# Pre-LN SiLU attention with a folded top-2 MoE: where the post-attention residual is stored, and how side work is interleaved into the attention slots

A Trainium2 kernel in Tile, reviewed for correctness before it was run.

## The reference

~~~python
import numpy as np
import jax
import jax.numpy as jnp
def _softmax(x, axis=-1):
    return jax.nn.softmax(x, axis=axis)
def _gelu(x):
    return jax.nn.gelu(x, approximate=True)
def _silu(x):
    return jax.nn.silu(x)
def _sigmoid(x):
    return jax.nn.sigmoid(x)
def _layernorm(x, axis=-1, eps=1e-05):
    m = jnp.mean(x, axis=axis, keepdims=True)
    v = jnp.var(x, axis=axis, keepdims=True)
    return (x - m) / jnp.sqrt(v + eps)
def _scatter_add(tgt, idx, src, axis=0):
    return tgt.at[idx].add(src)
def _segment_sum(src, seg, n):
    return jax.ops.segment_sum(src, seg, n)
kernel_name = 'mk_seq_preln_d1_jaxref_r8_1a4176'
def setup_inputs(seed: int=0):
    np.random.seed(seed)
    _w = jnp.asarray
    def _L0_attn_setup():
        import jax, jax.numpy as jnp
        import numpy as np
        NUM_HEADS = 8
        MAXLEN = 256
        NEG = -4294967295.0
        def silu(x):
            return x * jax.nn.sigmoid(x)
        key = jax.random.key(seed)
        ks = jax.random.split(key, 6)
        B, S, D = (4, 256, 128)
        std = 0.02
        return {'x': jax.random.normal(ks[0], (B, S, D), jnp.float32), 'Wq': jax.random.normal(ks[1], (D, D), jnp.float32) * std, 'Wk': jax.random.normal(ks[2], (D, D), jnp.float32) * std, 'Wv': jax.random.normal(ks[3], (D, D), jnp.float32) * std, 'Wu': jax.random.normal(ks[4], (D, D), jnp.float32) * std, 'rel_bias': jax.random.normal(ks[5], (2 * MAXLEN - 1, NUM_HEADS), jnp.float32) * std}
    _L0_attn_in = _L0_attn_setup()
    def _L0_ffn_setup():
        import jax, jax.numpy as jnp
        import numpy as np
        D_MODEL = 128
        HIDDEN = 512
        NUM_EXPERTS = 8
        TOP_K = 2
        key = jax.random.key(seed)
        k_x, k_g, k_in, k_out = jax.random.split(key, 4)
        bound_in = 1.0 / HIDDEN
        bound_out = 1.0 / D_MODEL
        x = jax.random.normal(k_x, (2, 256, D_MODEL), dtype=jnp.float32)
        w_gate = jax.random.uniform(k_g, (NUM_EXPERTS, D_MODEL), dtype=jnp.float32, minval=-D_MODEL ** (-0.5), maxval=D_MODEL ** (-0.5))
        w_in = jax.random.uniform(k_in, (NUM_EXPERTS, HIDDEN, D_MODEL), dtype=jnp.float32, minval=-bound_in, maxval=bound_in)
        w_out = jax.random.uniform(k_out, (NUM_EXPERTS, D_MODEL, HIDDEN), dtype=jnp.float32, minval=-bound_out, maxval=bound_out)
        return {'x': x, 'w_gate': w_gate, 'w_in': w_in, 'w_out': w_out}
    _L0_ffn_in = _L0_ffn_setup()
    _d = {'L0_attn_x': _L0_attn_in['x'], 'L0_attn_Wq': _L0_attn_in['Wq'], 'L0_attn_Wk': _L0_attn_in['Wk'], 'L0_attn_Wv': _L0_attn_in['Wv'], 'L0_attn_Wu': _L0_attn_in['Wu'], 'L0_attn_rel_bias': _L0_attn_in['rel_bias'], 'L0_ffn_w_gate': _L0_ffn_in['w_gate'], 'L0_ffn_w_in': _L0_ffn_in['w_in'], 'L0_ffn_w_out': _L0_ffn_in['w_out']}
    _x0 = _d['L0_attn_x']
    _d['L0_attn_x'] = jax.random.normal(jax.random.fold_in(jax.random.key(seed), 1), (4, 1024, 128), dtype=_x0.dtype)
    del _x0
    return _d
def reference(L0_attn_x, L0_attn_Wq, L0_attn_Wk, L0_attn_Wv, L0_attn_Wu, L0_attn_rel_bias, L0_ffn_w_gate, L0_ffn_w_in, L0_ffn_w_out):
    def _L0_attn_ref(x, Wq, Wk, Wv, Wu, rel_bias):
        import jax, jax.numpy as jnp
        import numpy as np
        NUM_HEADS = 8
        MAXLEN = 256
        NEG = -4294967295.0
        def silu(x):
            return x * jax.nn.sigmoid(x)
        B, S, D = x.shape
        H = NUM_HEADS
        hd = D // H
        Q = (x @ Wq).reshape(B, S, H, hd).transpose(0, 2, 1, 3)
        K = (x @ Wk).reshape(B, S, H, hd).transpose(0, 2, 1, 3)
        V = (x @ Wv).reshape(B, S, H, hd).transpose(0, 2, 1, 3)
        U = x @ Wu
        Q, K, V = (silu(Q), silu(K), silu(V))
        scores = jnp.einsum('bhsd,bhtd->bhst', Q, K)
        pos = jnp.arange(S)
        rel_idx = pos[:, None] - pos[None, :] + MAXLEN - 1
        bias = rel_bias[rel_idx]
        scores = scores + bias.transpose(2, 0, 1)[None]
        scores = scores / jnp.sqrt(jnp.asarray(hd, jnp.float32))
        causal = jnp.tril(jnp.ones((S, S), jnp.float32))
        scores = jnp.where(causal[None, None] == 0, NEG, scores)
        key_mask = jnp.sign(jnp.abs(K).sum(-1))
        scores = jnp.where(key_mask[:, :, None, :] == 0, NEG, scores)
        weights = silu(scores)
        attn = jnp.einsum('bhst,bhtd->bhsd', weights, V)
        attn = attn.transpose(0, 2, 1, 3).reshape(B, S, D)
        return attn * silu(U)
    def _L0_ffn_ref(x, w_gate, w_in, w_out):
        import jax, jax.numpy as jnp
        import numpy as np
        D_MODEL = 128
        HIDDEN = 512
        NUM_EXPERTS = 8
        TOP_K = 2
        B, S, D = x.shape
        E = w_in.shape[0]
        xt = x.reshape(-1, D)
        logits = (xt @ w_gate.T).astype(jnp.float32)
        top_logits, top_idx = jax.lax.top_k(logits, TOP_K)
        top_gates = jax.nn.softmax(top_logits, axis=-1).astype(x.dtype)
        gates = (jax.nn.one_hot(top_idx, E, dtype=x.dtype) * top_gates[..., None]).sum(axis=1)
        y = jnp.zeros_like(xt)
        for e in range(E):
            h = xt @ w_in[e].T
            y = y + gates[:, e:e + 1] * (h @ w_out[e].T)
        return y.reshape(B, S, D)
    x = L0_attn_x
    x = x + _L0_attn_ref(_layernorm(x, axis=-1), L0_attn_Wq, L0_attn_Wk, L0_attn_Wv, L0_attn_Wu, L0_attn_rel_bias)
    x = x + _L0_ffn_ref(_layernorm(x, axis=-1), L0_ffn_w_gate, L0_ffn_w_in, L0_ffn_w_out)
    return x
_drawn_inputs = setup_inputs
def setup_inputs(seed=0):
    import zlib
    import numpy as np
    out = dict(_drawn_inputs(seed))
    spreads = {}
    factors = {'L0_attn_Wq': 8.0,
     'L0_attn_Wk': 8.0,
     'L0_attn_Wv': 8.0,
     'L0_attn_Wu': 8.0,
     'L0_attn_rel_bias': 8.0,
     'L0_ffn_w_gate': 200.0,
     'L0_ffn_w_in': 200.0,
     'L0_ffn_w_out': 200.0}
    for name, (base, spread) in spreads.items():
        noise = np.random.default_rng([zlib.crc32(name.encode()), seed]).standard_normal(out[name].shape)
        drawn = base * np.exp(spread * noise) if base else spread * noise
        out[name] = jnp.asarray(drawn.astype(out[name].dtype))
    for name, factor in factors.items():
        out[name] = (out[name] * factor).astype(out[name].dtype)
    return out
~~~

## The kernel before

This version deadlocked:

~~~text
DeadlockException: Deadlock detected!
Tile x23_1463 (needed by I-2265, InstTensorTensor from kernel.py::354) is waiting for a slot of tag 'x2' of pool 'bpool' (bufs=2); all of that tag's slots are held by x21_404, x22_852.
If the tiles on a line above must be live at the same time, raise bufs= for their tag or give some of them another tag.
  line 553, in kernel: with tile.TileContext(nc) as tc:
~~~

~~~python
from contextlib import ExitStack
import concourse.bass as bass
import concourse.tile as tile
from concourse import mybir
from concourse.masks import make_identity
from concourse._compat import with_exitstack
F32 = mybir.dt.float32
BF16 = mybir.dt.bfloat16
AF = mybir.ActivationFunctionType
ALU = mybir.AluOpType
AX = mybir.AxisListType
PSUM = bass.MemoryType.PSUM
DRAM = bass.MemoryType.DRAM
P = 128
H = 8
HD = 16
NQ = 4
MAXLEN = 256
NEAR = 384
TAB = 512
SB = 512
TPB = SB // P
E = 8
HID = 512
EPS = 1e-5
NEG = -4294967295.0
SCALE = 1.0 / HD**0.5
OFF = -3.0e38
EULER = 2.718281828459045
@with_exitstack
def preln_silu_attention_moe(
    ctx: ExitStack,
    tc: tile.TileContext,
    x: bass.AP,
    wq: bass.AP,
    wk: bass.AP,
    wv: bass.AP,
    wu: bass.AP,
    rel_biasT: bass.AP,
    w_gateT: bass.AP,
    w_in: bass.AP,
    w_outT: bass.AP,
    out: bass.AP,
):
    nc = tc.nc
    B, S, D = x.shape
    NR = rel_biasT.shape[1]
    NT = S // P
    NB = S // SB
    NC = HID // P
    cpool = ctx.enter_context(tc.tile_pool(name="cpool", bufs=1))
    xpool = ctx.enter_context(tc.tile_pool(name="xpool", bufs=B))
    bpool = ctx.enter_context(tc.tile_pool(name="bpool", bufs=2))
    wpool = ctx.enter_context(tc.tile_pool(name="wpool", bufs=3))
    spool = ctx.enter_context(tc.tile_pool(name="spool", bufs=2))
    wload = ctx.enter_context(tc.tile_pool(name="wload", bufs=2))
    dpool = ctx.enter_context(tc.tile_pool(name="dram", bufs=1, space=DRAM))
    ps_s = ctx.enter_context(tc.tile_pool(name="ps_s", bufs=1, space=PSUM))
    ps_a = ctx.enter_context(tc.tile_pool(name="ps_a", bufs=1, space=PSUM))
    ps_m = ctx.enter_context(tc.tile_pool(name="ps_m", bufs=3, space=PSUM))
    def misc():
        return ps_m.tile([P, SB], F32, tag="misc", name="misc")
    xs = [xpool.tile([P, NT, D], F32, tag="x", name=f"x{b}") for b in range(B)]
    def load_x(b, blk):
        t0 = blk * TPB
        nc.sync.dma_start(
            xs[b][:, t0 : t0 + TPB, :],
            x[b, blk * SB : (blk + 1) * SB, :].rearrange("(i p) d -> p i d", p=P),
        )
    NPAD = MAXLEN - 1 + TAB
    rb = cpool.tile([H, NPAD], F32, tag="rb", name="rb")
    nc.sync.dma_start(rb[:, NPAD - NR :], rel_biasT)
    load_x(0, 0)
    wcat = cpool.tile([P, 4, D], F32, tag="wcat", name="wcat")
    for i, w in ((1, wk), (0, wq), (2, wv), (3, wu)):
        nc.scalar.dma_start(wcat[:, i, :], w)
    nc.vector.tensor_copy(
        rb[:, : NPAD - NR], rb[:, NPAD - NR : NPAD - NR + 1].to_broadcast([H, NPAD - NR])
    )
    ext = dpool.tile([H, NPAD], F32, tag="ext", name="ext")
    nc.sync.dma_start(ext[:, :], rb)
    load_x(0, 1)
    near = cpool.tile([P, 2, NQ, TAB], F32, tag="near", name="near")
    for par in range(2):
        nc.sync.dma_start(
            near[:, par, :, :],
            bass.AP(
                ext.tensor, ext.offset + par * NPAD, [[1, P], [2 * NPAD, NQ], [1, TAB]]
            ),
        )
    cfar = cpool.tile([P, H], F32, tag="cfar", name="cfar")
    nc.scalar.dma_start(
        cfar, bass.AP(rel_biasT.tensor, rel_biasT.offset, [[0, P], [NR, H]])
    )
    def near_of(k0, par, d0, n):
        a = near[:, par, k0, TAB - 1 - d0 : TAB - d0]
        return bass.AP(a.tensor, a.offset, [list(a.ap[0]), [TAB, 2], [-1, n]])
    wgT = cpool.tile([P, E], F32, tag="wgT", name="wgT")
    nc.scalar.dma_start(wgT, w_gateT)
    experts_in = []
    for e0 in range(0, E, 2):
        if e0 in (0, 4):
            load_x(1, e0 // 4)
        both = []
        for tag, w in (("w_in", w_in), ("w_out", w_outT)):
            t = wload.tile([P, 2, NC, D], F32, tag=tag, name=f"{tag}_{e0}")
            nc.sync.dma_start(t, w[e0 : e0 + 2].rearrange("e (c p) d -> p e c d", p=P))
            both.append(t)
        experts_in.append(both)
    for n in range(2 * NB, B * NB):
        load_x(n // NB, n % NB)
    ident = cpool.tile([P, P], F32, tag="ident", name="ident")
    make_identity(nc, ident)
    mhalf = cpool.tile([P, TPB], F32, tag="mhalf", name="mhalf")
    nc.gpsimd.memset(mhalf, -0.5)
    wk2 = cpool.tile([P, 2, D], F32, tag="wk2", name="wk2")
    nc.vector.memset(wk2, 0.0)
    for par in range(2):
        nc.vector.tensor_copy(
            wk2[:, par, :].rearrange("p (k q c) -> p k q c", k=NQ, q=2)[:, :, par, :],
            wcat[:, 1, :].rearrange("p (k q c) -> p k q c", k=NQ, q=2)[:, :, par, :],
        )
    vps = [cpool.tile([P, NT, 2, NQ, 2, HD], F32, tag=f"vp{i}", name=f"vp{i}") for i in range(2)]
    euler = cpool.tile([P, TPB], F32, tag="euler", name="euler")
    ones8 = cpool.tile([P, H], BF16, tag="ones8", name="ones8")
    rank = cpool.tile([P, TPB, E], F32, tag="rank", name="rank")
    def constants():
        nc.vector.memset(vps[0], 0.0)
        nc.vector.tensor_scalar(cfar, cfar, SCALE, None, ALU.mult)
        nc.gpsimd.memset(ones8, 1.0)
        nc.gpsimd.affine_select(
            out=ones8, in_=ones8, compare_op=ALU.is_ge, fill=0.0,
            base=0, pattern=[[-HD, H]], channel_multiplier=1,
        )
        nc.gpsimd.affine_select(
            out=ones8, in_=ones8, compare_op=ALU.is_ge, fill=0.0,
            base=HD - 1, pattern=[[HD, H]], channel_multiplier=-1,
        )
        for par in range(2):
            diag = near[:, par, :, TAB - P :]
            nc.gpsimd.affine_select(
                out=diag, in_=diag, compare_op=ALU.is_ge, fill=NEG,
                base=P - 1, pattern=[[0, NQ], [-1, P]], channel_multiplier=-1,
            )
        nc.gpsimd.memset(euler, EULER)
        nc.gpsimd.iota(
            rank, pattern=[[0, TPB], [-1, E]], base=E, channel_multiplier=0,
            allow_small_or_imprecise_dtypes=True,
        )
        nc.vector.memset(vps[1], 0.0)
    wfold = cpool.tile([P, E, D], F32, tag="wfold", name="wfold")
    LATER = True
    def fold():
        for e0, both in zip(range(0, E, 2), experts_in):
            for e in range(2):
                yield 0.9, 0.0, 0.27, not LATER
                pt = misc()
                for c in range(NC):
                    nc.tensor.matmul(
                        pt[:, :D], both[0][:, e, c, :], both[1][:, e, c, :],
                        start=(c == 0), stop=(c == NC - 1),
                    )
                nc.scalar.copy(wfold[:, e0 + e, :], pt[:, :D])
    def layernorm_T(src, dst, copy):
        yield 0.0, 1.1, 0.0, LATER
        st = spool.tile([P, TPB, 3], F32, tag="st", name="st")
        for i in range(0, TPB, 2):
            nc.vector.bn_stats(
                st[:, i : i + 2, :].rearrange("p i s -> p (i s)"),
                src[:, i : i + 2, :].rearrange("p i d -> p d i"),
            )
        rs = spool.tile([P, TPB], F32, tag="rs", name="rs")
        nc.vector.tensor_scalar(rs, st[:, :, 2], 1.0 / D, EPS, ALU.mult, ALU.add)
        nm = spool.tile([P, TPB], F32, tag="nm", name="nm")
        nc.vector.tensor_scalar(nm, st[:, :, 1], -1.0, None, ALU.mult)
        rstd = spool.tile([P, TPB], F32, tag="rstd", name="rstd")
        nc.gpsimd.tensor_tensor(rstd, rs, mhalf, ALU.pow)
        xn = spool.tile([P, TPB, D], F32, tag="xn", name="xn")
        for i in range(TPB):
            nc.gpsimd.tensor_scalar(
                xn[:, i, :], src[:, i, :], nm[:, i : i + 1], rstd[:, i : i + 1],
                ALU.add, ALU.mult,
            )
        yield 0.0, 0.0, 0.0, LATER
        on_act = copy == nc.scalar.copy
        yield 0.45, 0.0 if on_act else 0.69, 0.58 if on_act else 0.0, LATER
        pt = misc()
        for i in range(TPB):
            nc.tensor.transpose(pt[:, i * P : (i + 1) * P], xn[:, i, :], ident)
        copy(dst, pt)
    batches = {}
    def prepare(b, blk):
        if blk == 0:
            batches[b] = {
                "qT": bpool.tile([P, S], F32, tag="qT", name=f"qT{b}"),
                "kT": bpool.tile([P, 2, S], F32, tag="kT", name=f"kT{b}"),
                "vu": bpool.tile([P, NT, 2 * D], F32, tag="vu", name=f"vu{b}"),
                "x2": bpool.tile([P, NT, D], F32, tag="x2", name=f"x2{b}"),
                "vp": vps[b % 2],
            }
        qT, kT, vu, vp = (batches[b][n] for n in ("qT", "kT", "vu", "vp"))
        t0 = blk * TPB
        s0 = blk * SB
        xnT = spool.tile([P, SB], F32, tag="xnT", name="xnT")
        yield from layernorm_T(xs[b][:, t0 : t0 + TPB, :], xnT, nc.scalar.copy)
        for par in range(2):
            yield 0.86, 0.0, 0.6, par == 0
            pt = misc()
            nc.tensor.matmul(pt, wk2[:, par, :], xnT, start=True, stop=True)
            nc.scalar.activation(kT[:, par, s0 : s0 + SB], pt, AF.Silu)
        yield 0.86, 0.7, 0.6, not LATER
        pt = misc()
        nc.tensor.matmul(pt, wcat[:, 0, :], xnT, start=True, stop=True)
        nc.scalar.activation(qT[:, s0 : s0 + SB], pt, AF.Silu)
        nz = spool.tile([P, 2, SB], BF16, tag="nz", name="nz")
        nc.vector.tensor_scalar(nz, kT[:, :, s0 : s0 + SB], 0.0, None, ALU.not_equal)
        for i0 in range(0, TPB, 2):
            yield 0.9, 0.0, 0.6, i0 == 0
            pt = misc()
            for i in range(i0, i0 + 2):
                nc.tensor.matmul(
                    pt[:, (i - i0) * 2 * D : (i - i0 + 1) * 2 * D],
                    xnT[:, i * P : (i + 1) * P],
                    wcat[:, 2:, :].rearrange("p w d -> p (w d)"),
                    start=True, stop=True,
                )
            nc.scalar.activation(
                vu[:, t0 + i0 : t0 + i0 + 2, :].rearrange("p i d -> p (i d)"), pt, AF.Silu
            )
        yield 0.6, 0.19, 0.0, LATER
        pt = misc()
        for i in range(TPB):
            for par in range(2):
                nc.tensor.matmul(
                    pt[:, i * H : (i + 1) * H], nz[:, par, i * P : (i + 1) * P], ones8,
                    start=(par == 0), stop=(par == 1),
                )
        kmask = spool.tile([P, TPB, H], F32, tag="kmask", name="kmask")
        nc.vector.tensor_scalar(
            kmask.rearrange("p i h -> p (i h)"), pt[:, : TPB * H], 0.0, None, ALU.not_equal
        )
        for par in range(2):
            nc.gpsimd.tensor_tensor(
                vp[:, t0 : t0 + TPB, par, :, par, :],
                vu[:, t0 : t0 + TPB, :D].rearrange("p i (k q c) -> p i k q c", k=NQ, q=2)[
                    :, :, :, par, :
                ],
                kmask.rearrange("p i (k q) -> p i k q", q=2)[:, :, :, par]
                .unsqueeze(3)
                .to_broadcast([P, TPB, NQ, HD]),
                ALU.mult,
            )
    def attend(b, blk):
        qT, kT, vp = (batches[b][n] for n in ("qT", "kT", "vp"))
        q0 = blk * SB
        acc = ps_a.tile([P, SB], F32, tag="av", name="av")
        batches[b]["acc", blk] = acc
        def extent(j):
            lo = max(q0, j * P)
            n = q0 + SB - lo
            d0 = lo - j * P
            return lo, n, d0, n if d0 == 0 else max(0, min(n, NEAR - d0))
        def near_columns(unit):
            return sum(extent(j)[3] for _, j in unit)
        jd = blk * TPB
        by_parity = [
            [[(par, j)] for j in range(jd + 1)] + [[(par, jd + 1), (par, jd + 3)]]
            for par in range(2)
        ]
        units = by_parity[0] + by_parity[1] + [[(0, jd + 2), (1, jd + 2)]]
        far = [u for u in units if near_columns(u) < SB // 2]
        rest = [u for u in units if near_columns(u) >= SB // 2]
        units = []
        while far or rest:
            if far:
                units.append(far.pop(0))
            if rest:
                units.append(rest.pop(0))
        last = units[-1][-1]
        def scores(unit):
            ps = ps_s.tile([P, NQ, SB], F32, tag="sc", name="sc")
            w = wpool.tile([P, NQ, SB], F32, tag="w", name="w")
            parts = []
            c = 0
            for par, j in unit:
                lo, n, d0, nn = extent(j)
                for k in range(NQ):
                    nc.tensor.matmul(
                        ps[:, k, c : c + n],
                        kT[k * 32 : (k + 1) * 32, par, j * P : (j + 1) * P],
                        qT[k * 32 : (k + 1) * 32, lo : lo + n],
                        start=True, stop=True,
                    )
                parts.append((par, j, c, n, d0, nn))
                c += n
            for k0 in range(0, NQ, 2):
                c1 = 0
                for par, j, c, n, d0, nn in parts:
                    if nn:
                        nc.vector.tensor_tensor(
                            w[:, k0 : k0 + 2, c : c + nn],
                            ps[:, k0 : k0 + 2, c : c + nn],
                            near_of(k0, par, d0, nn),
                            ALU.add,
                        )
                        c1 = c + nn
                if c1:
                    nc.scalar.activation(
                        w[:, k0 : k0 + 2, :c1], w[:, k0 : k0 + 2, :c1], AF.Silu, scale=SCALE
                    )
                for par, j, c, n, d0, nn in parts:
                    if nn < n:
                        for k in range(k0, k0 + 2):
                            h = 2 * k + par
                            nc.scalar.activation(
                                w[:, k, c + nn : c + n], ps[:, k, c + nn : c + n], AF.Silu,
                                bias=cfar[:, h : h + 1], scale=SCALE,
                            )
            return parts, w
        def weigh(parts, w):
            for par, j, c, n, _, _ in parts:
                for k in range(NQ):
                    nc.tensor.matmul(
                        acc[k * 32 : (k + 1) * 32, SB - n :],
                        vp[:, j, par, k, :, :].rearrange("p q c -> p (q c)"),
                        w[:, k, c : c + n],
                        start=((par, j) == (0, 0)), stop=((par, j) == last),
                    )
        def load(unit):
            dve = act = 0.0
            for _, j in unit:
                _, n, _, nn = extent(j)
                if nn:
                    dve += 2 * (0.16 + 0.00208 * nn)
                    act += 2 * (0.1 + 0.0019 * nn)
                if nn < n:
                    act += 4 * (0.12 + 0.00095 * (n - nn))
            return dve, act
        return units, scores, weigh, load
    def finish(b, blk, then):
        vu, x2, acc = (batches[b][n] for n in ("vu", "x2", ("acc", blk)))
        t0 = blk * TPB
        yield 0.0, 0.0, 0.59, not LATER
        av_sb = spool.tile([P, SB], F32, tag="av_sb", name="av_sb")
        nc.scalar.copy(av_sb, acc)
        yield 0.45, 0.69, 0.0, LATER
        pt = misc()
        for i in range(TPB):
            nc.tensor.transpose(pt[:, i * P : (i + 1) * P], av_sb[:, i * P : (i + 1) * P], ident)
        at = spool.tile([P, TPB, D], F32, tag="at", name="at")
        nc.vector.tensor_tensor(
            at, pt.rearrange("p (i d) -> p i d", d=D), vu[:, t0 : t0 + TPB, D:], ALU.mult
        )
        nc.gpsimd.tensor_tensor(
            x2[:, t0 : t0 + TPB, :], at, xs[b][:, t0 : t0 + TPB, :], ALU.add
        )
        after.add(then)
    def experts(b, blk):
        x2 = batches[b]["x2"]
        t0 = blk * TPB
        xT = spool.tile([P, SB], F32, tag="x2T", name="x2T")
        yield from layernorm_T(x2[:, t0 : t0 + TPB, :], xT, nc.vector.tensor_copy)
        yield 1.0, 0.19, 0.0, LATER
        pt = misc()
        for i in range(TPB):
            nc.tensor.matmul(
                pt[:, i * E : (i + 1) * E], xT[:, i * P : (i + 1) * P], wgT,
                start=True, stop=True,
            )
        lg = spool.tile([P, TPB, E], F32, tag="lg", name="lg")
        nc.vector.tensor_copy(lg.rearrange("p i e -> p (i e)"), pt[:, : TPB * E])
        def small(tag):
            return spool.tile([P, TPB], F32, tag=tag, name=tag)
        def eight(tag):
            return spool.tile([P, TPB, E], F32, tag=tag, name=tag)
        def wide(t):
            return t.unsqueeze(2).to_broadcast([P, TPB, E])
        def first_of_largest(v, k):
            m = small(f"m{k}")
            nc.vector.tensor_reduce(m, v, AX.X, ALU.max)
            oh = eight(f"oh{k}")
            nc.vector.tensor_tensor(oh, v, wide(m), ALU.is_equal)
            nc.vector.tensor_tensor(oh, oh, rank, ALU.mult)
            top = small(f"top{k}")
            nc.vector.tensor_reduce(top, oh, AX.X, ALU.max)
            nc.vector.tensor_tensor(oh, oh, wide(top), ALU.is_equal)
            return m, oh
        yield 0.0, 1.0, 0.0, LATER
        m1, oh1 = first_of_largest(lg, 1)
        yield 0.0, 1.6, 0.0, LATER
        rest = eight("rest")
        nc.vector.scalar_tensor_tensor(rest, oh1, OFF, lg, ALU.mult, ALU.add)
        m2, oh2 = first_of_largest(rest, 2)
        d = small("d")
        nc.vector.tensor_tensor(d, m2, m1, ALU.subtract)
        ex = small("ex")
        nc.gpsimd.tensor_tensor(ex, euler, d, ALU.pow)
        yield 0.0, 0.0, 0.0, LATER
        yield 0.0, 1.0, 0.0, LATER
        den = small("den")
        nc.vector.tensor_scalar(den, ex, 1.0, None, ALU.add)
        g1 = small("g1")
        nc.vector.reciprocal(g1, den)
        g2 = small("g2")
        nc.vector.tensor_tensor(g2, ex, g1, ALU.mult)
        nc.vector.tensor_tensor(oh1, oh1, wide(g1), ALU.mult)
        nc.vector.tensor_tensor(oh2, oh2, wide(g2), ALU.mult)
        gates = eight("gates")
        nc.vector.tensor_tensor(gates, oh1, oh2, ALU.add)
        EH = SB // D
        y = spool.tile([P, TPB, D], F32, tag="y", name="y")
        for i in range(TPB):
            gy = spool.tile([P, E, D], F32, tag="gy", name="gy")
            for e0 in range(0, E, EH):
                yield 0.86, 0.69, 0.0, not LATER
                pt = misc()
                nc.tensor.matmul(
                    pt, xT[:, i * P : (i + 1) * P],
                    wfold[:, e0 : e0 + EH, :].rearrange("p e d -> p (e d)"),
                    start=True, stop=True,
                )
                nc.vector.tensor_tensor(
                    gy[:, e0 : e0 + EH, :],
                    pt.rearrange("p (e d) -> p e d", d=D),
                    gates[:, i, e0 : e0 + EH].unsqueeze(2).to_broadcast([P, EH, D]),
                    ALU.mult,
                )
            nc.gpsimd.tensor_tensor(gy[:, :4, :], gy[:, :4, :], gy[:, 4:, :], ALU.add)
            nc.gpsimd.tensor_tensor(gy[:, :2, :], gy[:, :2, :], gy[:, 2:4, :], ALU.add)
            nc.gpsimd.tensor_tensor(gy[:, 0, :], gy[:, 0, :], gy[:, 1, :], ALU.add)
            nc.gpsimd.tensor_tensor(y[:, i, :], gy[:, 0, :], x2[:, t0 + i, :], ALU.add)
        nc.sync.dma_start(
            out[b, blk * SB : (blk + 1) * SB, :].rearrange("(i p) d -> p i d", p=P), y
        )
    class Lane:
        def __init__(self):
            self.parts = []
            self.ahead = None
        def add(self, part):
            self.parts.append(part)
        def peek(self):
            while self.ahead is None and self.parts:
                self.ahead = next(self.parts[0], None)
                if self.ahead is None:
                    self.parts.pop(0)
            return self.ahead
        def run(self):
            self.ahead = next(self.parts[0], None)
            if self.ahead is None:
                self.parts.pop(0)
    lanes = closing, before, after = Lane(), Lane(), Lane()
    SIDE = 1.8
    SLOT = 3.7
    left = [0.0, 0.0, 0.0]
    def open_slot(dve, act):
        for i, (had, more) in enumerate(zip(left, (SIDE, SLOT - dve, SLOT - act))):
            left[i] = min(had, 0.9) + more
        stopped.clear()
        ran.clear()
    stopped = set()
    ran = set()
    def side(most=100.0):
        while len(stopped) < len(lanes) and most > 0.0:
            for lane in lanes:
                if lane in stopped:
                    continue
                ahead = lane.peek()
                if (
                    ahead is None
                    or (ahead[-1] and lane in ran)
                    or any(t > max(l, 0.0) for t, l in zip(ahead, left))
                ):
                    stopped.add(lane)
                    continue
                for i in range(3):
                    left[i] -= ahead[i]
                most -= ahead[0]
                lane.run()
                ran.add(lane)
                if most <= 0.0:
                    break
    with tc.manual_schedule():
        before.add(prepare(0, 0))
        while before.peek():
            before.run()
            if batches and "ready" not in batches:
                batches["ready"] = True
                constants()
        pending = None
        for b in range(B):
            for blk in range(NB):
                if (b, blk) == (0, 0):
                    before.add(prepare(0, 1))
                    after.add(fold())
                    before.add(prepare(1, 0))
                    before.add(prepare(1, 1))
                elif blk == 0 and b + 1 < B:
                    before.add(prepare(b + 1, 0))
                    before.add(prepare(b + 1, 1))
                units, scores, weigh, load = attend(b, blk)
                for unit in units:
                    now = scores(unit)
                    open_slot(*load(unit))
                    side(0.8)
                    if pending:
                        pending[0](*pending[1:])
                        if pending[0] is not weigh:
                            pb, pblk = pending_of
                            closing.add(finish(pb, pblk, experts(pb, pblk)))
                    pending = (weigh, *now)
                    side()
                pending_of = b, blk
                print('LAG',b,blk,[len(l.parts) for l in lanes],[round(x,2) for x in left])
                if (b, blk) == (0, 0):
                    while before.peek() and len(before.parts) > 2:
                        before.run()
                elif blk == NB - 1:
                    while before.peek():
                        before.run()
        pending[0](*pending[1:])
        for lane in lanes:
            while lane.peek():
                lane.run()
        closing.add(finish(B - 1, NB - 1, experts(B - 1, NB - 1)))
        for lane in lanes:
            while lane.peek():
                lane.run()
_INS = [
    "L0_attn_x", "L0_attn_Wq", "L0_attn_Wk", "L0_attn_Wv", "L0_attn_Wu", "L0_attn_rel_bias",
    "L0_ffn_w_gate", "L0_ffn_w_in", "L0_ffn_w_out",
]
def kernel(**inputs):
    import numpy as np
    import concourse.bacc as bacc
    from concourse.bass_utils import run_bass_kernel_spmd
    nc = bacc.Bacc("TRN2", target_bir_lowering=False, num_devices=1)
    arrays, args = {}, []
    for name in _INS:
        a = np.asarray(inputs[name])
        if name == "L0_ffn_w_gate":
            a = a.T
        elif name == "L0_attn_rel_bias":
            a = a[::-1].T
        elif name == "L0_ffn_w_out":
            a = a.transpose(0, 2, 1)
        a = np.ascontiguousarray(a)
        arrays[f"in_{name}"] = a
        args.append(
            nc.dram_tensor(f"in_{name}", a.shape, mybir.dt.from_np(a.dtype), kind="ExternalInput").ap()
        )
    shape = inputs["L0_attn_x"].shape
    args.append(nc.dram_tensor("out_0", shape, F32, kind="ExternalOutput").ap())
    with tile.TileContext(nc) as tc:
        preln_silu_attention_moe(tc, *args)
    r = run_bass_kernel_spmd(nc, [arrays], core_ids=[0])
    return r.results[0]["out_0"]
~~~

## The change

The kernel runs layernorm, SiLU attention with relative bias, and a top-2 mixture of experts in one manually ordered instruction stream. Preparation, closing and expert work are cut into steps and fitted into the slots between attention units. This revision drops the separate `x2` buffer: the residual sum is written back into the resident `xs[b]` tile, so expert work may lag by any number of batches without holding a rotating slot. It also makes the accumulator copy free in the slot budget and makes the list of stopped lanes local to each `side` call, so the copy goes out in the slot where its block ends.

~~~diff
--- before.py
+++ after.py
@@ -194,9 +194,8 @@
             batches[b] = {
                 "qT": bpool.tile([P, S], F32, tag="qT", name=f"qT{b}"),
                 "kT": bpool.tile([P, 2, S], F32, tag="kT", name=f"kT{b}"),
                 "vu": bpool.tile([P, NT, 2 * D], F32, tag="vu", name=f"vu{b}"),
-                "x2": bpool.tile([P, NT, D], F32, tag="x2", name=f"x2{b}"),
                 "vp": vps[b % 2],
             }
         qT, kT, vu, vp = (batches[b][n] for n in ("qT", "kT", "vu", "vp"))
         t0 = blk * TPB
@@ -337,11 +336,11 @@
                     act += 4 * (0.12 + 0.00095 * (n - nn))
             return dve, act
         return units, scores, weigh, load
     def finish(b, blk, then):
-        vu, x2, acc = (batches[b][n] for n in ("vu", "x2", ("acc", blk)))
+        vu, acc = (batches[b][n] for n in ("vu", ("acc", blk)))
         t0 = blk * TPB
-        yield 0.0, 0.0, 0.59, not LATER
+        yield 0.0, 0.0, 0.0, not LATER
         av_sb = spool.tile([P, SB], F32, tag="av_sb", name="av_sb")
         nc.scalar.copy(av_sb, acc)
         yield 0.45, 0.69, 0.0, LATER
         pt = misc()
@@ -351,13 +350,13 @@
         nc.vector.tensor_tensor(
             at, pt.rearrange("p (i d) -> p i d", d=D), vu[:, t0 : t0 + TPB, D:], ALU.mult
         )
         nc.gpsimd.tensor_tensor(
-            x2[:, t0 : t0 + TPB, :], at, xs[b][:, t0 : t0 + TPB, :], ALU.add
+            xs[b][:, t0 : t0 + TPB, :], at, xs[b][:, t0 : t0 + TPB, :], ALU.add
         )
         after.add(then)
     def experts(b, blk):
-        x2 = batches[b]["x2"]
+        x2 = xs[b]
         t0 = blk * TPB
         xT = spool.tile([P, SB], F32, tag="x2T", name="x2T")
         yield from layernorm_T(x2[:, t0 : t0 + TPB, :], xT, nc.vector.tensor_copy)
         yield 1.0, 0.19, 0.0, LATER
@@ -454,13 +453,12 @@
     left = [0.0, 0.0, 0.0]
     def open_slot(dve, act):
         for i, (had, more) in enumerate(zip(left, (SIDE, SLOT - dve, SLOT - act))):
             left[i] = min(had, 0.9) + more
-        stopped.clear()
         ran.clear()
-    stopped = set()
     ran = set()
     def side(most=100.0):
+        stopped = set()
         while len(stopped) < len(lanes) and most > 0.0:
             for lane in lanes:
                 if lane in stopped:
                     continue
~~~

## The check

The check is the build for the chip, then a run in the instruction-level simulator with its race detector on. The run must end, and the outputs must be finite and agree with the reference within bounds. The ways it can end:

A. it passes
B. a data race: two accesses to the same memory (SBUF, PSUM or DRAM) that nothing orders, a PSUM bank conflict among them
C. a semaphore race: a wait that different increments can meet, or an increment or clear that is not ordered with a wait and can change what the wait sees
D. deadlock or hang: instructions wait on each other for ever, whether the build finds the cycle, the simulator stops, or the run times out
E. NaN or inf turns up in an output or on the way
F. wrong values: finite, but they differ from the reference by more than the check allows
G. a read of memory that was never written or still holds another tile's data, or an access out of bounds
H. the build refuses the kernel: no space, an operand or instruction that the hardware rules do not allow, or a check of the builder such as low-precision accumulation
I. the chip stops the program with an error

## The review, before the run

**Residual storage (the reported deadlock).** `x2` had two slots, and lagging expert work kept `x21` and `x22` alive. The sum now goes into `xs[b][:, t0 : t0 + TPB, :]`. `xpool` has `bufs=B`, which is 4, for four tiles of tag `x`, so nothing waits for a slot.
- Apart from the add itself, the original x of a block is read only by `prepare(b, blk)`, through `layernorm_T`. That is fully emitted before `attend(b, blk)`, because of the `before.run()` drains. The overwrite comes later, in `finish`.
- `experts` starts only after `after.add(then)`, which follows the write. Output and second input are the same elements, so the add is safe in place.

**`acc`, tag `av`, one slot: least trust.** It is enough that the copy is emitted before the next block's first `weigh`.
- In unit 0 of a block the old `weigh` runs, `closing.add(finish(...))` follows, and then `side()` runs.
- `stopped` is now local, so the empty closing lane seen in `side(0.8)` does not block it. The first step costs 0.0 and carries `not LATER`, so the test `t > max(l, 0.0)` cannot refuse it.
- The new accumulator is first written in unit 1, after the copy.
- The second finish step needs PE 0.45 and DVE 0.69. Closing is the first lane. A slot gives PE at least 1.8 and DVE at least 3.7 − 2.77 = 0.93. It therefore always runs in unit 1, and the lane is empty again well before the next block (blocks have 5 or 13 units).

**`qT`, `kT`, `vu`, two slots each.** Batch b+2 takes the slots of batch b.
- `prepare(2, 0)` starts in (1,0). The LATER flags put its stats no earlier than unit 0, the empty step in unit 1, transposes in unit 2, `kT` in unit 3 and `vu` in unit 4.
- All `scores` of batch 0 are already emitted, and `finish(0, 1)` reads `vu0` in unit 1. The order holds for batch 3 as well.

**`vps`.** These are permanent tiles shared by parity. The last `weigh` of batch b runs in unit 0 of the next batch, and the earliest overwrite is about unit 5. The zero halves are never written after their memset.

**`spool` tags shared by two lanes.** `xn` lives across steps in both `before` and `after`. Each lane has at most one layernorm open, so two slots suffice. `st`, `rs`, `nm` and `rstd` live within one step. `xnT`, `nz`, `x2T`, `y`, `gy` and the gating tiles each belong to one lane.

**Weight loads on the sync queue.** `w_in_4` waits for the first fold pair and `w_in_6` for the second. Fold costs PE 0.9 and ACT 0.27 and heads the `after` lane through 18 slots, so it ends in time. Local `stopped` only gives it more chances.

**PSUM.** There are 4 + 1 + 3 = 8 banks. The first unit is (0,0) with n = 512, so `start` covers all of `acc`; `last` is (1, jd+2). The row tiles of `scores` go to four different banks. Each `misc` tile is written and read in one step.

**Indices.** In `near`, the bias index works out as 255 + query − key. Beyond 384 columns it is clamped to 510, which matches `cfar`. The diagonal mask keeps i − p ≥ 0. A pair unit fills 384 + 128 or 256 + 256 columns, so `w` is fully written.

**Numerics.** Activations and products are fp32; the bf16 tiles hold only 0/1 mask values. The masked score reaches Silu as a large negative finite number and should give zero. The gates use e^(m2−m1) with a non-positive exponent. The residual added to `y` is the updated `xs[b]`, as the reference asks.

**Leftovers.** No reference to `batches[b]["x2"]` or the outer `stopped` remains. The `print` is harmless. The final drain empties the lanes, adds the last `finish` and drains again; `after` is last in `lanes`, so the last experts are emitted. Removing `x2` frees 8 KiB per partition.

What stays open is code past the old deadlock point, which that build never finished scheduling, and any simulator-only surprise.

A 0.84, B 0.02, C 0.01, D 0.06, E 0.01, F 0.03, G 0.01, H 0.01, I 0.01

Forecast: A.

## The result

The version passed the check.

## Why

**The slot that stopped the earlier build.** `x2` had two slots. In code order, `x21` and `x22` get their first writes in `finish` of batches 1 and 2. `x23` gets its first write in `finish(3, 0)`, at the GpSimd add on line 354. The last read of each tile is the `y` add in `experts`, which sits in the `after` lane, served after `closing`.

The tool text shows `x21` still held when `x23` needed a slot. So reads of `x21` that would free it had not been scheduled; `after` is served last, and its backlog left them behind the write that waited. That write and the `y` add are both on GpSimd. The write of `x23` waited for `x21` or `x22`, and their release lay behind that write.

**Why it cannot return.** The sum now goes to `xs[b][:, t0 : t0 + TPB, :]`. Tag `x` has `bufs=B`, which is 4, for four tiles, so no write to it waits for a slot. `experts` reads only `xs[b]`, `wgT`, `wfold`, constants and tiles of its own lane, so its lag holds no rotating batch tile. With `xpool` at two slots, `load_x(2, ...)` would have had to wait for work on batch 0 (not run).

**Original x against the overwrite.** `prepare(b, blk)` is the only user of the original values apart from the add itself. The three `before.run()` loops (before the block loop, at the end of (0,0), at the end of each batch) emit it in full before `attend(b, blk)`, and `finish` comes after that block's last `weigh`. The add reads and writes the same elements, and `after.add(then)` follows it. Had `then` been queued before the add, the expert layernorm could have taken x without the attention term.

**The single `av` slot.** In unit 0 of a block the old `weigh` is emitted, `finish` is queued, and `side()` emits `nc.scalar.copy(av_sb, acc)`. Its cost of 0.0 cannot be refused, and the local `stopped` forgets that the lane was empty in `side(0.8)`. The new block's first `weigh` comes in unit 1.

Counted by hand, the older settings also keep this order. The copy would go out in unit 1's `side(0.8)`, still ahead of that `weigh`: it needs ACT 0.59, and a slot leaves at least 3.7 − 2.63 = 1.07. A copy emitted after that `weigh` would leave the new accumulator waiting for a slot that only the copy can free.

**Two-slot `qT`, `kT`, `vu`.** Batch b+2 first writes `kT` and `qT` no earlier than unit 3 of block (b+1, 0), and `vu` no earlier than unit 4. All scores of batch b precede that block, and `finish(b, 1)` reads `vu` in unit 1.

**Weight loads.** `w_in_4` and `w_in_6` wait for fold steps. By the kernel's own cost figures, the eight fold steps need PE 7.2 and the three preparations about 16.3, against 18 slots of 1.8, or 32.4. The earlier build also got as far as `x22` holding a slot, which lies past the preparation of batch 2.

**What is not settled.** The change has three edits: the storage, the zero cost and the local `stopped`. No run separates them. The storage edit answers the printed deadlock; whether the other two were needed is open. No `LAG` output is shown, so the true backlog is unknown. Raising `bufs` for `x2` to 4 would cost 8 KiB more per partition and was not run.

## On a chip

The pass rests on the simulator's model of Silu, of `pow` on GpSimd and of `bn_stats` over interleaved rows; no chip run is shown. The Trainium skill's page "ScalarE: Activation LUTs" says the chip evaluates such functions from fitted cubic tables with per-function error budgets, so Silu at scores near −1e9 and the error margin remain to be checked there. Real time per slot is open too: `SIDE` and `SLOT` are figures in the code.

## The review in hindsight

The forecast was right. The deciding step was to follow the residual into `xs[b]`, match four tiles against `bufs=B`, and show that the last reader of the original x is emitted before the overwrite. The review then placed the `av` copy in unit 0, before the next block's first `weigh` in unit 1, and used the unit counts (5 and 13) to show that the closing lane is empty again in time.

One argument was thinner than the rest. "Fold costs PE 0.9 and ACT 0.27 and heads the `after` lane through 18 slots, so it ends in time" leaves out that `before` is served first and draws on the same PE budget. Adding up both lanes' costs, or noting that the earlier build had already given `x22` a slot, would have supported it better. The conclusion stands.

## What to carry to other kernels

When emission order is fixed by hand and work may lag, list every rotating tile that the lagging work still reads. If its release is emitted behind the first write that needs its slot, on the same engine or dependent on that write, the build can deadlock, as with `x2`; a release that does not depend on the waiting write can still come, as the fold steps do for `w_in_4`. Writing the result into a tile that is resident anyway removes the wait; then check that every reader of the old contents is emitted before the overwrite and every reader of the new contents after it.
